# A change to a kernel

A Trainium2 kernel in raw Bass. Each change is traced through the code before it is run; then its result is given, and at the end why.

## The inputs

From the reference program:

~~~python
kernel_name = 'mk_cond_resid_d4_seqx_r4_557a2e'
~~~

The reference program's inputs, by name, type and shape:

~~~text
x: float32 [8, 256, 256]
itok_B_0_2: int32 [8]
fside_Bx8_0: float32 [8, 8]
condB_sharedgateprob: float32 [8]
itok_B_0_8: int32 [8]
itok_B_0_7: int32 [8]
L0_cond_expert_wi: float32 [4, 256, 1024]
L0_cond_expert_wo: float32 [4, 1024, 256]
L0_cond_share_wi: float32 [3, 256, 1024]
L0_cond_share_wo: float32 [3, 1024, 256]
L0_cond_gate_vecs: float32 [3, 4]
L0_cond_gate_w1: float32 [1024, 256]
L0_cond_gate_w2: float32 [256, 4]
L1_cond_Wg: float32 [8, 256, 1024]
L1_cond_Wu: float32 [8, 256, 1024]
L1_cond_Wd: float32 [8, 1024, 256]
L1_cond_Sg: float32 [256, 1024]
L1_cond_Su: float32 [256, 1024]
L1_cond_Sd: float32 [1024, 256]
L2_cond_W1: float32 [10, 256, 64]
L2_cond_b1: float32 [10, 64]
L2_cond_W2: float32 [10, 64, 256]
L2_cond_b2: float32 [10, 256]
L2_cond_gamma: float32 [10, 256]
L2_cond_beta: float32 [10, 256]
L3_cond_weight: float32 [8, 256, 256]
L3_cond_bias: float32 [8, 256]
~~~

## The kernel

This version passes the check below. Parts that the changes do not touch are left out, as marked.

~~~python
import math
import concourse.bass as bass
from concourse import mybir
from contextlib import ExitStack
B, S, D, F = 8, 256, 256, 1024
P = 128
DT = D // P
FT = F // P
NB = 4
BLK = B * S // NB
NSH = 3
NE1 = 9
# ... lines 13 to 17 left out
L0_ALL = NB * L0_STEPS
EX_CH = L0_STEPS // 2
# ... lines 20 to 26 left out
PAIRS = FT // 2
NSS = NS * 2 * PAIRS
GU_AT = [0, 1, 3, 4]
D_AT = [2, 2, 5, 5]
L1_CH = 6
# ... lines 32 to 46 stand in the diff
def gu_at(p):
    return 2 * p - 2
def dn_at(p):
    return 2 * p - 1
def stream_table():
    t = [("first", 0), ("first", 1)] + [("plain", o) for o in range(PLAIN0)]
    t += [("expert", q) for q in range(NB * EX_CH)]
# ... lines 54 to 56 left out
def build(nc, xT_d, sh_d, ex_d, l1_d, types_d, types_row_d, gvec_d, gw1_d, gw2_d, prob_d, sgate_d, w1_d, w2_d, b1_d, cols_d, w3_d, bias_d, ident_d, out_d):
# ... lines 58 to 78 left out
    xh = place("x_hi", [P, DT, B * S], f32r)
    xl = place("x_lo", [P, DT, B * S], f32r)
    acc = place("shared_sums", [P, NSH, DT, BLK], f32)
    gw1 = place("gate_w1", [P, 8, D], f32)
    hid = place("hidden", [P, 2, 2, BLK], f32r)
# ... lines 84 to 111 left out
    xt = [place("x_sums0", [P, 2, 4, BLK], f32r, over="weights"),
          place("x_sums1", [P, 2, 4, BLK], f32r, over="shared_sums")]
    gu = [place(f"gate_up{s}", [P, 2, 2, 7 * P], f32r, over="weights", skip=16 * K1 + SLOT * s) for s in range(PAIRS)]
    dn = [place(f"down{s}", [P, 2, 2, D], f32r, over="weights", skip=16 * K1 + SLOT * s + 14 * K1) for s in range(PAIRS)]
    xs = [place(f"x_sum_tiles{j}", [P, 4, BLK], f32, over=f"x_sums{j}", skip=8 * K1) for j in range(2)]
# ... lines 117 to 144 left out
    diag = place("rstd_diag", [P, 4, P], f32, over="shared_sums", skip=4 * B * D)
# ... lines 146 to 149 left out
    var = place("variance", [P, 4], f32, over="shared_sums", skip=small + 224)
    rstd = place("rstd", [P, 4], f32, over="shared_sums", skip=small + 256)
# ... lines 152 to 157 left out
    sq = place("squares", [P, DT, BLK], f32, over="raw", skip=4096)
# ... lines 159 to 161 left out
    with ctx:
# ... lines 163 to 166 left out
        up_ps = bank("up", 4)
# ... lines 168 to 172 left out
        first_hi, first_lo = sem("first_hi"), sem("first_lo")
        x_in = [sem(f"x_in{b}") for b in range(NB)]
# ... lines 175 to 198 left out
        chain = sem("dve_chain")
# ... lines 200 to 202 left out
        w2_centered, b2_sum, b2_done = sem("w2_centered"), sem("b2_sum"), sem("b2_done")
        l2_up, l2_hid, l2_down = sem("l2_up"), sem("l2_hid"), sem("l2_down")
        var_done = sem("var_done")
        centered, sq_low, sq_high = sem("centered"), sem("sq_low"), sem("sq_high")
# ... lines 207 to 210 left out
        hid_relu, sq_first = sem("hid_relu"), sem("sq_first")
# ... lines 212 to 220 left out
        w_sum, xt_sum, xt_hi, xt_lo = sem("w_sums"), sem("x_sums"), sem("x_sums_hi"), sem("x_sums_lo")
# ... lines 222 to 224 left out
        def x_block_of(j, i):
            return slice((2 * j + i) * BLK, (2 * j + i + 1) * BLK)
        def gate_ps(tb):
            return sums[0]
        def ex_slot(n):
            return slice(n // 2 % 2 * S, (n // 2 % 2 + 1) * S)
        def last_steps(step, hooks):
            for T in range(40):
                job = T // FT
                step(T, *LAST_JOBS[job])
                for h in hooks.get(T, []):
                    h()
        def placed(stages):
            hooks = {}
            for name in STAGES:
                for u in range(len(WHEN)):
                    if name in stages and name in WHEN[u]:
# ... lines 242 to 248 stand in the diff
        END = len(LAST_JOBS) - 1
        SUMMED = 3
        END_B = B - 1
        beta_at, split_at = slice(S, S + P), slice(0, S)
# ... lines 253 to 267 left out
        def x_of(g, i):
            return slice((2 * g + i) * BLK, (2 * g + i + 1) * BLK)
# ... lines 270 to 275 left out
        FIRST = [slice(0, 2 * P), slice(2 * P, 4 * P), slice(4 * P, CH)]
# ... lines 277 to 279 left out
        def _(sp):
            def chunk_free(key):
# ... lines 282 to 287 left out
                elif kind == "first":
                    sp.wait_ge(first_lo, (5, 7)[n])
# ... lines 290 to 302 left out
            load_chunk(("first", 1), sh_d[1])
# ... lines 304 to 313 left out
            for tb in range(NB):
                t = [sp.value_load(idx[0:1, 0, tb * 2 + i:tb * 2 + i + 1], min_val=0, max_val=2) for i in range(2)]
                t = [t[0], t[0] + 1, t[1], t[1] + 1]
                for q in range(EX_CH):
                    load_chunk(("expert", EX_CH * tb + q), ex_d[t[q // 4] * 4 + q % 4])
# ... lines 319 to 326 left out
            sp.wait_ge(x_mixed, NB)
# ... lines 328 to 340 left out
            for i in range(len(LAST_JOBS)):
                _, _, t, c, n = unit(i)
# ... lines 343 to 350 left out
        def _(pe):
# ... lines 352 to 355 left out
            def sh_product(out, a, b, v, first):
                wh, wl = (agu[a // 2 % 2][:, h, a % 2, b * P:(b + 1) * P] for h in range(2))
                vh, vl = v
                pe.matmul(out, wh, vh, start=first, stop=False, skip_group_check=True)
                pe.matmul(out, wh, vl, start=False, stop=False, skip_group_check=True)
                return pe.matmul(out, wl, vh, start=False, stop=True, skip_group_check=True)
            def plain_up(n):
                to, ss, f = n // 4, n // 2 % 2, n % 2
                w = lambda h, b: agu[0][:, h, ss, b * P:(b + 1) * P]
                out, t = up_ps[:, n % 4], x_of(0, to)
# ... lines 366 to 378 stand in the diff
                if n < 5:
                    pe.wait_ge(first_lo, (0, 4, 5, 5, 9)[n])
                if n >= 4:
                    pe.wait_ge(pl_lo, n - 3)
                for dt in range(DT):
                    b = ((0, 1), (3, 2))[f][dt]
                    last = product(out, w(0, b), w(1, b), xh[:, dt, t], xl[:, dt, t], dt == 0, dt == DT - 1)
                last.then_inc(pl_up, 1)
            def plain_down(n):
                to, ss, f = n // 4, n // 2 % 2, n % 2
                pe.wait_ge(pl_lo, n + 1)
                pe.wait_ge(first_lo, 6 + ss)
                for m in range(DT):
                    c = slice(m * P, (m + 1) * P)
# ... lines 393 to 395 left out
            def shared_up(a, part):
# ... lines 397 to 400 left out
                r11, r21, r22 = (xh[:, 0, t0], xl[:, 0, t0]), (xh[:, 1, t0], xl[:, 1, t0]), (xh[:, 1, t1], xl[:, 1, t1])
                x1, x2, x3, x4 = ((axt[g][:, 0, n], axt[g][:, 1, n]) for n in range(4))
                fresh = a in (2, 12)
                if part == "first":
# ... lines 405 to 418 left out
                if part == "second":
# ... lines 420 to 422 left out
                    sh_product(A, a, 4, x2, False).then_inc(sh_a[z], 1)
# ... lines 424 to 435 left out
            def shared_down(a, d):
# ... lines 437 to 443 left out
                for m in range(DT):
                    c = slice(m * P, (m + 1) * P)
# ... lines 446 to 448 left out
            def shared_slot(a):
                if a > 3:
                    shared_up(a, "first")
# ... lines 452 to 458 left out
            def l0_up(tb, n):
# ... lines 460 to 468 left out
                if f % 2 == 0:
                    pe.wait_ge(exin_lo, q + 1 + tb * EX_CH)
# ... lines 471 to 476 left out
            def l0_down(tb, n):
# ... lines 478 to 489 left out
                if f % 2 == 0:
                    pe.wait_ge(exout_lo, q + 1 + tb * EX_CH)
# ... lines 492 to 537 left out
            def pair_down(k, d):
# ... lines 539 to 543 left out
                if s == 0 and d < 2:
                    pe.wait_ge(sum_taken, NB * NJ + 2 * (2 * e + j) - 1 + to)
                    if k == 0 and to:
                        pe.wait_ge(gate_shift, NB)
# ... lines 548 to 558 left out
            def pair_up(e, j, s):
# ... lines 560 to 562 left out
                x1, x2, x3, x4 = ((xt[j][:, 0, i], xt[j][:, 1, i]) for i in range(4))
# ... lines 564 to 575 left out
                def second_products(m):
                    pe.wait_ge(q_done[m], 3 * k + 1)
                    block_product(A[m], s, m, 4, x2, False).then_inc(a_done[m], 1)
# ... lines 579 to 606 left out
                if fresh:
                    pe.wait_ge(xt_lo, 4 * j + 3)
# ... lines 609 to 613 left out
                if fresh:
                    pe.wait_ge(xt_lo, 4 * j + 4)
# ... lines 616 to 642 left out
            def last_down(n, N):
                pe.wait_ge(hid_lo, L0_ALL + n + 1)
                job, f = n // FT, n % FT
                if f == 0:
                    if job:
                        pe.wait_ge(x2_done, DT * job)
                    else:
                        pe.wait_ge(sum_taken, NB * NJ + 4 * NS - 1)
# ... lines 651 to 657 left out
            def b2_stage():
                pe.wait_ge(cols_full, 16 * B)
                pe.wait_ge(sum_taken, NB * NJ + 4 * NS)
                pe.matmul(unit_ps[0][:, 1, 0:DT * B], ones[:], cols[:, :, 0:DT], start=True, stop=True).then_inc(b2_sum, 1)
            def l2_up_stage(i):
                b0, nb, t0, c0, n = unit(i)
                pe.wait_ge(w_lo, PLAIN0 + L1_CH * NE1 + b0 + nb)
# ... lines 665 to 679 left out
            def mean_part(i, m):
                b0, nb, t0, c0, n = unit(i)
# ... lines 682 to 686 left out
            def mean_stage(i):
                b0, nb, t0, c0, n = unit(i)
# ... lines 689 to 705 left out
            def l2_down_stage(i):
                b0, nb, t0, c0, n = unit(i)
# ... lines 708 to 726 left out
            def var_stage(i):
                b0, nb, t0, c0, n = unit(i)
                pe.wait_ge(sq_low, i + 1)
                pe.wait_ge(sq_high, i + 1)
# ... lines 731 to 735 left out
            def rstd_stage(i):
                b0, nb, t0, c0, n = unit(i)
# ... lines 738 to 741 left out
            def l3_stage(i, part):
                b0, nb, t0, c0, n = unit(i)
# ... lines 744 to 773 left out
            def x_part(i, q):
                b0, nb, t0, c0, n = unit(i)
# ... lines 776 to 783 left out
            def scaled_part(i):
                b0, nb, t0, c0, n = unit(i)
# ... lines 786 to 837 left out
        def _(act):
# ... lines 839 to 843 left out
            def mixed_hi(tb):
                act.wait_ge(x_mixed, tb)
                sl = slice((tb - 1) * BLK, tb * BLK)
                A(xh[:, :, sl], x[:, :, sl], ACT.Copy).then_inc(x_hi, 1)
# ... lines 848 to 892 left out
            def x_in_hi(b):
                act.wait_ge(x_in[b], 16)
                A(xh[:, :, b * BLK:(b + 1) * BLK], x[:, :, b * BLK:(b + 1) * BLK], ACT.Copy).then_inc(xin_hi, 1)
# ... lines 896 to 899 left out
            def vec_exp():
                act.wait_ge(softp, 1)
                A(gp[:], gp[:], ACT.Exp, scale=10.0).then_inc(softe, 1)
# ... lines 903 to 998 left out
            def l0_block(tb, hooks):
                for n in range(L0_STEPS):
# ... lines 1001 to 1006 left out
                    A(hid[:, n % 2, 0, ex_slot(n)], up_ps[:, n % 4, 0:S], ACT.Relu).then_inc(hid_hi, 1)
# ... lines 1008 to 1021 left out
            def xt_hi_part(j, i):
                act.wait_ge(xt_sum, 4 * j + i + 1)
                A(xt[j][:, 0, i], xs[j][:, i], ACT.Copy).then_inc(xt_hi, 1)
# ... lines 1025 to 1061 left out
            for tb in range(1, NB - 1):
# ... lines 1063 to 1065 left out
            l0_block(NB - 1, hooks)
# ... lines 1067 to 1082 left out
            def pair_tiles(e, j, s):
# ... lines 1084 to 1115 left out
                if k == 3:
                    mixed_hi(NB)
# ... lines 1118 to 1131 left out
                        pair_tiles(e, j, s)
            tile_hi(NSS - 1, 3)
            def last_tile(n, N):
                f = n % FT
                act.wait_ge(up_done, L0_ALL + n + 1)
# ... lines 1137 to 1142 stand in the diff
                else:
                    act.wait_ge(d_done, 4 * (NSS - 1) + n + 1)
                A(hi[:, f % 2, 0:N], cu[:, f % 2, 0:N], ACT.Copy).then_inc(hid_hi, 1)
            def late_hi(b):
# ... lines 1147 to 1151 left out
                A(w1r[:, b, 0], raw[:, s, 512:640], ACT.Copy)
                act.wait_ge(w2_centered, b + 1)
                A(w2[b][:, 0], raw[:, s, 640:896], ACT.Copy).then_inc(w_hi, 1)
            def unit_hi(ready, done, i, dt):
# ... lines 1156 to 1161 stand in the diff
                act.wait_ge(sq_high, i + 1)
                for b in range(b0, b0 + nb):
                    c = slice(b % 2 * S, (b % 2 + 1) * S)
                    for dt in range(DT):
                        last = A(y[:, dt, c], y[:, dt, c], ACT.Copy, scale=cols[:, b, 2 + dt:3 + dt])
                last.then_inc(y_scaled, 1)
            def hid_hi_stage(i):
                b0, nb, t0, c0, n = unit(i)
# ... lines 1170 to 1175 left out
                for b in range(b0, b0 + nb):
                    c = slice(b % 2 * S, (b % 2 + 1) * S)
# ... lines 1178 to 1186 left out
            def diag_stage(i):
                b0, nb, t0, c0, n = unit(i)
                act.wait_ge(rstd_done, i + 1)
                for q in range(c0 // P, (c0 + n) // P):
                    last = A(diag[:, q], ident[:], ACT.Copy, scale=rstd[:, q:q + 1])
                last.then_inc(diag_done, 1)
            def beta_hi_part():
                act.wait_ge(l3_done, 2)
                for dt in range(DT):
                    A(xh[:, dt, beta_at], cols[:, END_B, 4 + dt:5 + dt].to_broadcast([P, P]), ACT.Copy).then_inc(beta_hi, 1)
            def split_hi_part(i):
                b0, nb, t0, c0, n = unit(i)
                for dt in range(DT):
                    act.wait_ge(centered, DT * i + dt + 1)
                    A(xh[:, dt, split_at], y[:, dt, c0:c0 + n], ACT.Copy,
                      scale=cols[:, b0, 2 + dt:3 + dt]).then_inc(split_hi, 1)
            def both_hi(ready, done, i):
                for dt in range(DT):
# ... lines 1205 to 1212 stand in the diff
            hooks[1] = [lambda: last_gate_up_hi(3)]
            hooks[2] = [lambda: last_down_hi(2)]
            last_steps(lambda T, tok, N: last_tile(T, N), hooks)
            for T in range(40, 60):
                for h in hooks.get(T, []):
                    h()
        @block.gpsimd
        def _(pool):
            def lo_part(dst, src, hi):
                return nc.gpsimd.tensor_tensor(dst, src, hi.bitcast(f32), ALU.subtract)
            def expert_lo(q):
                s = raw_slot(("expert", q))
                pool.wait_ge(exin_hi, q + 1)
                lo_part(exin[:, q % 2, 1], raw[:, s, 0:512], exin[:, q % 2, 0]).then_inc(exin_lo, 1)
            def mixed_lo(tb):
                pool.wait_ge(x_hi, tb)
                sl = slice((tb - 1) * BLK, tb * BLK)
                lo_part(xl[:, :, sl], x[:, :, sl], xh[:, :, sl]).then_inc(x_lo, 1)
            def mixed_lo_part(tb, dt):
                pool.wait_ge(x_hi, tb)
                sl = slice((tb - 1) * BLK, tb * BLK)
                last = lo_part(xl[:, dt, sl], x[:, dt, sl], xh[:, dt, sl])
                if dt == DT - 1:
                    last.then_inc(x_lo, 1)
            for dst, src in ((types, types_d), (gvec, gvec_d), (sg, sgate_d), (prob, prob_d), (gw2, gw2_d)):
                pool.dma_start(dst[:], src).then_inc(const_full, 16)
            G = nc.gpsimd.tensor_tensor
            def shared_sums(p):
# ... lines 1241 to 1249 left out
                G(s1, l21, l22, ALU.add).then_inc(sh_sum, 1)
                pool.wait_ge(sh_sum, 4 * p - 3)
                G(s2, s1, l11, ALU.subtract).then_inc(sh_sum, 1)
                G(s3, l11, l21, ALU.subtract).then_inc(sh_sum, 1)
                pool.wait_ge(sh_sum, 4 * p - 2)
                G(s4, l12, s2, ALU.subtract).then_inc(sh_sum, 1)
            def shared_up_lo(p):
# ... lines 1257 to 1259 left out
                for m in range(2):
                    lo_part(agu[r][:, 1, m, 0:3 * P], src[:, m, 0:3 * P], agu[r][:, 0, m, 0:3 * P])
                    last = lo_part(agu[r][:, 1, m, 3 * P:7 * P], aws[r][:, m, 3 * P:7 * P], agu[r][:, 0, m, 3 * P:7 * P])
                last.then_inc(w_lo, 1)
            def shared_down_lo(p):
                key = ("plain", dn_at(p))
                pool.wait_ge(w_hi, dn_at(p) + 1)
                for i in range(2):
                    t = adn[(2 * p + i) % 4]
                    last = lo_part(t[:, 1].rearrange("p f n -> p (f n)"), raw[:, raw_slot(key), i * 512:(i + 1) * 512],
                                   t[:, 0].rearrange("p f n -> p (f n)"))
                last.then_inc(w_lo, 1)
            def shared_x_sum(gr, i):
                a, b = x_of(gr, 0), x_of(gr, 1)
                x1, x2, x3, x4 = (axs[gr][:, n] for n in range(4))
# ... lines 1275 to 1281 left out
                (lambda: G(x1, x[:, 0, b], x[:, 0, a], ALU.subtract), lambda: G(x2, x[:, 1, b], x1, ALU.subtract),
                 lambda: G(x3, x[:, 1, b], x[:, 0, b], ALU.subtract),
                 lambda: G(x4, x[:, 1, a], x2, ALU.subtract))[i]().then_inc(sxt_sum, 1)
            def shared_x_lo(gr, i):
                pool.wait_ge(sxt_hi, 4 * gr + i + 1)
                lo_part(axt[gr][:, 1, i], axs[gr][:, i], axt[gr][:, 0, i]).then_inc(sxt_lo, 1)
            def x_sum(j, i):
                a, b = x_block_of(j, 0), x_block_of(j, 1)
                x1, x2, x3, x4 = (xs[j][:, n] for n in range(4))
                if i in (1, 3):
                    pool.wait_ge(xt_sum, 4 * j + (i + 1) // 2)
# ... lines 1293 to 1301 stand in the diff
                G(x1, x[:, 0, b], x[:, 0, a], ALU.subtract).then_inc(xt_sum, 1)
                pool.wait_ge(xt_sum, 4 * j + 1)
                G(x2, x[:, 1, b], x1, ALU.subtract).then_inc(xt_sum, 1)
                G(x3, x[:, 1, b], x[:, 0, b], ALU.subtract).then_inc(xt_sum, 1)
                pool.wait_ge(xt_sum, 4 * j + 2)
                G(x4, x[:, 1, a], x2, ALU.subtract).then_inc(xt_sum, 1)
            def x_sums_lo(j):
                for i in range(4):
                    pool.wait_ge(xt_hi, 4 * j + i + 1)
                    lo_part(xt[j][:, 1, i], xs[j][:, i], xt[j][:, 0, i]).then_inc(xt_lo, 1)
            def weight_sums(e, s):
# ... lines 1313 to 1322 left out
                G(s1, l21, l22, ALU.add).then_inc(w_sum, 1)
                pool.wait_ge(w_sum, base + 1)
                G(s2, s1, l11, ALU.subtract).then_inc(w_sum, 1)
                G(s3, l11, l21, ALU.subtract).then_inc(w_sum, 1)
                pool.wait_ge(w_sum, base + 2)
                G(s4, l12, s2, ALU.subtract).then_inc(w_sum, 1)
            def gate_up_lo(e, s):
# ... lines 1330 to 1332 left out
                for m in range(2):
                    lo_part(gu[s][:, 1, m, 0:3 * P], src[:, m, 0:3 * P], gu[s][:, 0, m, 0:3 * P])
                    last = lo_part(gu[s][:, 1, m, 3 * P:7 * P], ws[s][:, m, 3 * P:7 * P], gu[s][:, 0, m, 3 * P:7 * P])
                last.then_inc(w_lo, 1)
            def halves_lo(o, dst):
                pool.wait_ge(w_hi, o + 1)
                src = raw[:, raw_slot(("plain", o))].rearrange("p (m n) -> p m n", m=2)
                for m in range(2):
                    last = lo_part(dst[m][1], src[:, m], dst[m][0])
# ... lines 1342 to 1350 left out
            def early_sum(s, n):
# ... lines 1352 to 1358 left out
                if n == 0:
                    G(s1, l21, l22, ALU.add).then_inc(w_sum, 1)
                    G(s3, l11, l21, ALU.subtract).then_inc(w_sum, 1)
                else:
                    pool.wait_ge(w_sum, 4 * s + 1)
                    G(s2, s1, l11, ALU.subtract).then_inc(w_sum, 1)
                    pool.wait_ge(w_sum, 4 * s + 3)
                    G(s4, l12, s2, ALU.subtract).then_inc(w_sum, 1)
            def early_up_lo(s, n):
# ... lines 1368 to 1370 left out
                if n < 2:
                    lo_part(gu[s][:, 1, m, 0:3 * P], src[:, m, 0:3 * P], gu[s][:, 0, m, 0:3 * P])
                else:
                    last = lo_part(gu[s][:, 1, m, 3 * P:7 * P], ws[s][:, m, 3 * P:7 * P], gu[s][:, 0, m, 3 * P:7 * P])
                    if n == 3:
                        last.then_inc(w_lo, 1)
            def early_down_lo(n):
                o = PLAIN0 + D_AT[0]
                pool.wait_ge(w_hi, o + 1)
                last = lo_part(dn[n][:, 1].rearrange("p f n -> p (f n)"), l1_src(o)[:, n * 512:(n + 1) * 512],
# ... lines 1381 to 1399 left out
            AFTER = {2: load_gate, 3: lambda: early_sum(0, 0), 4: lambda: early_sum(0, 1),
                     5: lambda: early_sum(1, 0), 6: lambda: early_sum(1, 1)}
            for n in range(4):
                AFTER[9 + n] = lambda n=n: early_up_lo(0, n)
# ... lines 1404 to 1412 stand in the diff
                for d in range(4):
                    pool.wait_ge(sh_down[d], NA - 2)
                x_sum(0, 0)
# ... lines 1416 to 1432 stand in the diff
                gate_up_lo(e, 2)
                if e:
                    weight_sums(e, 3)
                gate_up_lo(e, 3)
                if e == 0:
                    pool.wait_ge(x_experts, 2)
                    last_block = slice((NB - 1) * BLK, NB * BLK)
                    G(x[:, :, last_block], x[:, :, last_block], xl[:, :, last_block].bitcast(f32), ALU.add).then_inc(x_low_added, 1)
                down_lo(e, 2)
                if e == 0:
                    pool.wait_ge(x_mixed, NB)
                    x_sums(1)
                    mixed_lo(NB)
                    x_sums_lo(1)
# ... lines 1447 to 1459 left out
            def w3_plus_one(b):
                s = raw_slot(("plain", PLAIN0 + L1_CH * NE1 + b))
                pool.wait_ge(raw_full[s], late_fill(b))
                for dt in range(DT):
                    w = raw[:, s, dt * (D + P):dt * (D + P) + P]
                    last = G(w, w, ident[:], ALU.add)
                last.then_inc(w3_added, 1)
            def late_lo(b):
# ... lines 1468 to 1470 left out
                lo_part(w3[b][:, 1], raw[:, s, 0:512], w3[b][:, 0])
                lo_part(w1r[:, b, 1], raw[:, s, 512:640], w1r[:, b, 0])
                lo_part(w2[b][:, 1], raw[:, s, 640:896], w2[b][:, 0]).then_inc(w_lo, 1)
            def row_sum(i):
                b0, nb, t0, c0, n = unit(i)
                pool.wait_ge(x2_done, DT * (i + 1))
                if i > 1:
                    pool.wait_ge(xs_lo, i - 1)
                else:
                    pool.wait_ge(w_lo, PLAIN0 + L1_CH * NE1 + B)
                G(xst[:], x[:, 0, t0:t0 + n], x[:, 1, t0:t0 + n], ALU.add).then_inc(xs_sum, 1)
# ... lines 1482 to 1498 stand in the diff
                pool.wait_ge(var_eps, i + 1)
                G(rstd[:, q], var[:, q], mhalf[:, q], ALU.pow).then_inc(rstd_done, 1)
            pool.wait_ge(ident_full, 16)
            for b in range(B):
# ... lines 1503 to 1507 left out
            hooks = placed({"xs": row_sum, "square": square_lo_stage, "eps": rstd_stage})
            for T in range(60):
                for h in hooks.get(T, []):
                    h()
        @block.vector
        def _(dve):
# ... lines 1514 to 1519 left out
            def constants():
# ... lines 1521 to 1525 left out
                linked(V.tensor_scalar(omg[:], sg[:], -1.0, 1.0, ALU.mult, ALU.add))
                V.tensor_tensor(coef[:, 0:NE1 - 1, :], prob[:].rearrange("p b e -> p e b"),
                                omg[:].rearrange("p (o b) -> p o b", o=1).to_broadcast([P, NE1 - 1, B]), ALU.mult)
                V.tensor_copy(coef[:, NE1 - 1, :], sg[:]).then_inc(consts, 1)
            def expert_weights():
                dve.wait_ge(softe, 1)
                linked(V.tensor_reduce(gmax[:], gp[:], AX.X, ALU.add))
                linked(V.reciprocal(gmax[:], gmax[:]))
                linked(V.tensor_tensor(gp[:], gp[:], gmax[:].rearrange("p (t o) -> p t o", o=1).to_broadcast([P, 3, 4]),
                                       ALU.mult))
                for t in range(3):
                    dst = wab if t == 0 else wtmp
                    for s in range(2):
                        last = V.tensor_scalar(dst[:, s], typesf[:], float(t), gp[:, t, t + s:t + s + 1],
                                               ALU.is_equal, ALU.mult)
                    linked(last)
                    if t:
                        linked(V.tensor_tensor(wab[:], wab[:], wtmp[:], ALU.add))
# ... lines 1544 to 1552 left out
            def shared_added(a, i, ps):
                V.tensor_tensor(cg[:, i], ps, cg[:, i], ALU.add).then_inc(sh_c[a % 2], 1)
# ... lines 1555 to 1560 left out
            def x_in_lo(b):
                dve.wait_ge(xin_hi, 4 - b)
                sl = slice(b * BLK, (b + 1) * BLK)
                V.tensor_tensor(xl[:, :, sl], x[:, :, sl], xh[:, :, sl].bitcast(f32), ALU.subtract).then_inc(xin_lo, 1)
            first_lo_part(first_hi, 1, agu[0][:, 1, 0, FIRST[0]], raw[:, 0, FIRST[0]], agu[0][:, 0, 0, FIRST[0]], first_lo)
            for n, (dt, to) in enumerate(((0, 0), (1, 0))):
                first_lo_part(first_hi, 2 + n, xl[:, dt, x_of(0, to)], x[:, dt, x_of(0, to)], xh[:, dt, x_of(0, to)], first_lo)
            first_lo_part(first_hi, 4, agu[0][:, 1, 0, FIRST[1]], raw[:, 0, FIRST[1]], agu[0][:, 0, 0, FIRST[1]], first_lo)
            first_lo_part(first_hi, 5, agu[0][:, 1, 1, 0:4 * P], raw[:, 0, FIRST[2]], agu[0][:, 0, 1, 0:4 * P], first_lo)
# ... lines 1570 to 1573 left out
            def first_down_lo(i):
                flat = lambda h: adn[i][:, h].rearrange("p f n -> p (f n)")
                first_lo_part(first_hi, 6 + i, flat(1), raw[:, 1, i * 512:(i + 1) * 512], flat(0), first_lo)
# ... lines 1577 to 1626 left out
            def l0_take(tb, jj):
# ... lines 1628 to 1631 left out
                if s == 0:
                    V.tensor_scalar(ex, pair[:, :, 0:S], w, None, ALU.mult).then_inc(sum_taken, 1)
                else:
                    dve.wait_ge(sum_taken, NJ * tb + jj)
                    V.scalar_tensor_tensor(ex, pair[:, :, 0:S], w, ex, ALU.mult, ALU.add).then_inc(sum_taken, 1)
# ... lines 1637 to 1690 left out
            def l0_block(tb):
                for n in range(L0_STEPS):
# ... lines 1693 to 1700 left out
                    V.scalar_tensor_tensor(hid[:, n % 2, 1, ex_slot(n)], up_ps[:, n % 4, 0:S], 0.0,
                                           hid[:, n % 2, 0, ex_slot(n)].bitcast(f32), ALU.max, ALU.subtract).then_inc(hid_lo, 1)
# ... lines 1703 to 1732 left out
            def added(m, i, ps):
                t = (cg[:, RING[i]], cu[:, i])[m]
                V.tensor_tensor(t, ps, t, ALU.add).then_inc(c_done[m], 1)
            def gated_tile(k, i, up):
                dve.wait_ge(sil_done, 4 * k + i + 1)
                V.tensor_tensor(cu[:, i], up, cg[:, RING[i]], ALU.mult).then_inc(gat_done, 1)
# ... lines 1739 to 1741 left out
            def pair_tiles(e, j, s):
# ... lines 1743 to 1748 left out
                if k:
                    if k == 1:
                        gate_shifted(NB)
                    tile_lo(k - 1, 3)
                else:
                    l0_take(NB - 1, NJ - 1)
# ... lines 1755 to 1760 left out
                if k == 1:
                    gate_probs(NB)
# ... lines 1763 to 1779 left out
                if k == 0:
                    gate_hidden(NB)
# ... lines 1782 to 1800 left out
            def last_take(job, tok, N):
                e = NE1 - 1
                dve.wait_ge(down_done, L0_ALL + FT * (job + 1))
                for dt in range(DT):
                    for h in range(N // S):
                        xb = x[:, dt, tok + h * S:tok + (h + 1) * S]
                        b = tok // S + h
                        last = V.scalar_tensor_tensor(xb, sums[1][:, dt, h * S:(h + 1) * S],
                                                      coef[:, e, b:b + 1], xb, ALU.mult, ALU.add)
                    last.then_inc(x2_done, 1)
            def last_tile(n, N):
                f = n % FT
                uu = up_ps[:, 2 + f % 2, :] if N == BLK else up_ps[:, f % 2, S:2 * S]
                dve.wait_ge(silu_done, n + 1)
# ... lines 1815 to 1820 stand in the diff
                dve.wait_ge(hid_hi, L0_ALL + n + 1)
                V.tensor_tensor(lo[:, f % 2, 0:N], cu[:, f % 2, 0:N], hi[:, f % 2, 0:N].bitcast(f32),
                                ALU.subtract).then_inc(hid_lo, 1)
                if f == 0 and n:
                    last_take(n // FT - 1, *LAST_JOBS[n // FT - 1])
            def center_w2(b):
# ... lines 1827 to 1832 stand in the diff
            def center_b2():
                V.tensor_scalar(minus_mean[:], ones[:], -1.0 / D, None, ALU.mult)
                dve.wait_ge(b2_sum, 1)
                linked(V.tensor_reduce(b2s[:], unit_ps[0][:, 1, 0:DT * B].rearrange("p (b t) -> p b t", t=DT), AX.X, ALU.add))
                V.scalar_tensor_tensor(b2c[:], b2s[:].rearrange("p (b t) -> p b t", t=1).to_broadcast([P, B, DT]),
                                       -1.0 / D, cols[:, :, 0:DT], ALU.mult, ALU.add).then_inc(b2_done, 1)
            def both_lo(ready, done, i):
                b0, nb, t0, c0, n = unit(i)
                for dt in range(DT):
                    dve.wait_ge(ready, DT * i + dt + 1)
                    V.tensor_tensor(xl[:, dt, t0:t0 + n], x[:, dt, t0:t0 + n], xh[:, dt, t0:t0 + n].bitcast(f32),
                                    ALU.subtract).then_inc(done, 1)
            def hid_stage(i):
                b0, nb, t0, c0, n = unit(i)
                c = slice(c0, c0 + n)
                if i != END:
# ... lines 1849 to 1851 left out
                    for dt in range(DT):
                        last = V.tensor_tensor(y[:, dt, c], x[:, dt, t0:t0 + n], unit_ps[i][:, 1, c], ALU.add)
# ... lines 1854 to 1856 left out
            def res_stage(i):
                b0, nb, t0, c0, n = unit(i)
# ... lines 1859 to 1863 left out
                for dt in range(DT):
                    for b in range(b0, b0 + nb):
                        c = slice(b % 2 * S, (b % 2 + 1) * S)
                        xc = x[:, dt, b * S:(b + 1) * S] if i == END else y[:, dt, c]
                        last = V.scalar_tensor_tensor(y[:, dt, c], unit_ps[i][:, dt, c], b2c[:, b, dt:dt + 1],
                                                      xc, ALU.add, ALU.add)
                    last.then_inc(centered, 1)
            def square_stage(i):
                b0, nb, t0, c0, n = unit(i)
# ... lines 1873 to 1878 stand in the diff
                qs = slice(c0 // P, (c0 + n) // P)
                V.tensor_scalar(var[:, qs], unit_ps[i][:, 1, qs], 1.0 / D, 1e-5, ALU.mult, ALU.add).then_inc(var_eps, 1)
            def norm_stage(i):
                b0, nb, t0, c0, n = unit(i)
                c = slice(c0, c0 + n)
                dve.wait_ge(y_scaled, i + 1)
                dve.wait_ge(rstd_bc, i + 1)
                for dt in range(DT):
                    V.tensor_tensor(y[:, dt, c], unit_ps[i][:, 1, c], y[:, dt, c], ALU.mult).then_inc(normed, 1)
            def add_stage(i):
                b0, nb, t0, c0, n = unit(i)
                for dt in range(DT):
                    dve.wait_ge(normed, DT * i + dt + 1)
                    for b in range(b0, b0 + nb):
                        c = slice(b % 2 * S, (b % 2 + 1) * S)
                        xb = x[:, dt, b * S:(b + 1) * S]
                        last = V.scalar_tensor_tensor(xb, xb, cols[:, b, 4 + dt:5 + dt], y[:, dt, c], ALU.add, ALU.add)
                    last.then_inc(x3_done, 1)
            def beta_lo_part():
                dve.wait_ge(l3_done, 2)
                for dt in range(DT):
                    dve.wait_ge(beta_hi, dt + 1)
                    V.tensor_tensor(xl[:, dt, beta_at], cols[:, END_B, 4 + dt:5 + dt].to_broadcast([P, P]),
                                    xh[:, dt, beta_at].bitcast(f32), ALU.subtract).then_inc(beta_lo, 1)
            def split_lo_part(i):
                b0, nb, t0, c0, n = unit(i)
                for dt in range(DT):
                    dve.wait_ge(split_hi, dt + 1)
                    V.scalar_tensor_tensor(xl[:, dt, split_at], y[:, dt, c0:c0 + n], cols[:, b0, 2 + dt:3 + dt],
                                           xh[:, dt, split_at].bitcast(f32), ALU.mult, ALU.subtract).then_inc(split_lo, 1)
            def base_stage(i):
                b0, nb, t0, c0, n = unit(i)
                dve.wait_ge(stored[i % 2], 32 * (i // 2))
                dve.wait_ge(small_full, 16 * late_small)
                for part in range(2):
                    dve.wait_ge(part_done, part + 1)
                    V.tensor_tensor(ostage[:, i % 2, c0 // P + part], part_ps[:, part], biasb[:, b0], ALU.add).then_inc(base_done, 1)
            def final_stage(i):
                b0, nb, t0, c0, n = unit(i)
                dve.wait_ge(rstd_done, i + 1)
                for part in range(2):
# ... lines 1920 to 1922 left out
                    V.scalar_tensor_tensor(ostage[:, i % 2, q], scaled_ps[:, part], rstd[:, q:q + 1],
                                           ostage[:, i % 2, q], ALU.mult, ALU.add).then_inc(out_ready, 1)
            def out_stage(i, part):
                b0, nb, t0, c0, n = unit(i)
# ... lines 1927 to 1932 left out
                V.tensor_tensor(ostage[:, i % 2, q:q + half],
                                unit_ps[i][:, part, 0:half * D].rearrange("p (q n) -> p q n", q=half),
                                biasb[:, b:b + 1].to_broadcast([P, half, D]), ALU.add).then_inc(out_ready, 1)
            hooks = placed({"x2": lambda i: both_lo(x2_hi, x2_lo, i), "x3l": lambda i: both_lo(x3_hi, x3_lo, i),
                            "hid": hid_stage, "res": res_stage, "square": square_stage, "eps": eps_stage,
# ... lines 1938 to 1943 stand in the diff
            hooks.setdefault(9, []).append(center_b2)
            last_steps(lambda T, tok, N: last_tile(T, N), hooks)
            for T in range(40, 60):
                if T == 42:
                    last_take(4, *LAST_JOBS[4])
                for h in hooks.get(T, []):
# ... lines 1950 to 2005 left out
~~~

## The check

Each version is built for the chip and then run in the instruction-level simulator with its race detector on. The run must end, and the outputs must be finite and agree with the reference within bounds. A version can fail by a data race, a semaphore race, a deadlock, NaN or inf, wrong values, a read of memory that it has not written, or a refusal by the build. The simulator fills memory that was never written with NaN and refuses most reads of bytes that still belong to an earlier tile.

## Change 1, to the kernel above

~~~diff
--- before.py
+++ after.py
@@ -32,15 +32,18 @@
 SLOT = 18 * 1024
 TILES = [(0, 0), (1, 1), (1, 0), (0, 1)]
 RING = [0, 1, 2, 0]
-STAGES = ["x2", "xs", "up", "mean", "hid", "down", "res", "square", "scale", "var", "eps", "diag", "rstd",
+STAGES = ["x2", "xs", "up", "mean", "within", "hid", "down", "res", "square", "scale", "var", "eps", "diag", "rstd",
           "norm", "add", "x3", "x3l", "l3a", "outa", "l3b", "outb"]
 WHEN = [dict(zip(STAGES, at)) for at in (
-    (9, 10, 11, 11, 11, 12, 12, 12, 13, 13, 13, 13, 14, 14, 14, 15, 15, 16, 16, 17, 18),
-    (17, 18, 19, 19, 19, 20, 20, 20, 21, 21, 21, 21, 22, 22, 22, 23, 23, 24, 25, 25, 26),
-    (25, 26, 27, 28, 28, 30, 30, 30, 31, 32, 32, 33, 34, 34, 35, 35, 36, 38, 38, 39, 39),
-    (34, 34, 35, 35, 35, 37, 37, 37, 38, 38, 38, 39, 41, 43, 43, 45, 45, 46, 48, 46, 50))]
+    (9, 10, 11, 11, 11, 11, 12, 12, 12, 13, 13, 13, 13, 14, 14, 14, 15, 15, 16, 16, 17, 18),
+    (17, 18, 19, 19, 19, 19, 20, 20, 20, 21, 21, 21, 21, 22, 22, 22, 23, 23, 24, 25, 25, 26),
+    (25, 26, 27, 28, 28, 28, 30, 30, 30, 31, 32, 31, 32, 34, 34, 35, 35, 36, 38, 38, 39, 39),
+    (34, 34, 35, 35, 35, 35, 37, 37, 37, 38, 39, 39, 40, 41, 43, 43, 45, 45, 46, 48, 46, 50))]
 for u in (0, 3):
     del WHEN[u]["xs"]
+for u in (1, 2, 3):
+    del WHEN[u]["within"]
+del WHEN[0]["hid"]
 WHEN += [{"x2": 42, "up": 43, "hid": 44, "down": 45, "res": 46, "square": 46, "split": 47, "var": 47, "eps": 49,
           "scaled": 48, "base": 51, "final": 52, "beta": 41}]
 STAGES += ["split", "beta", "scaled", "base", "final"]
@@ -242,7 +245,7 @@
                         hooks.setdefault(WHEN[u][name], []).append((u, STAGES.index(name), stages[name]))
             return {T: [lambda f=f, u=u: f(u) for u, _, f in sorted(v, key=lambda c: c[:2])] for T, v in hooks.items()}
         def late_step(b):
-            return b + 3
+            return b + 3 if b < 6 else b + 2
         def unit(u):
             t, n = LAST_JOBS[u]
             return t // S, n // S, t, t % BLK, n
@@ -366,13 +369,13 @@
                 if n == 0:
                     pe.wait_ge(first_hi, 2)
                     pe.matmul(out, w(0, 0), xh[:, 0, t], start=True, stop=False)
+                    pe.wait_ge(first_lo, 1)
+                    pe.matmul(out, w(1, 0), xh[:, 0, t], start=False, stop=False)
+                    pe.wait_ge(first_lo, 2)
+                    pe.matmul(out, w(0, 0), xl[:, 0, t], start=False, stop=False)
                     pe.wait_ge(first_hi, 3)
                     pe.matmul(out, w(0, 1), xh[:, 1, t], start=False, stop=False)
-                    pe.wait_ge(first_lo, 1)
-                    for dt in range(DT):
-                        pe.matmul(out, w(1, dt), xh[:, dt, t], start=False, stop=False)
-                    pe.wait_ge(first_lo, 2)
-                    pe.matmul(out, w(0, 0), xl[:, 0, t], start=False, stop=False)
+                    pe.matmul(out, w(1, 1), xh[:, 1, t], start=False, stop=False)
                     pe.wait_ge(first_lo, 3)
                     pe.matmul(out, w(0, 1), xl[:, 1, t], start=False, stop=True).then_inc(pl_up, 1)
                     return
@@ -1137,6 +1140,8 @@
                 if n >= 2:
                     act.wait_ge(gated_done, n - 1)
                 A(cg[:, f % 2, 0:N], up_ps[:, f % 2, 0:N], ACT.Silu).then_inc(silu_done, 1)
+                for h in within.get(n, []):
+                    h()
                 act.wait_ge(gated_done, n + 1)
                 if n >= 2:
                     act.wait_ge(down_done, L0_ALL + n - 1)
@@ -1156,6 +1161,13 @@
                 b0, nb, t0, c0, n = unit(i)
                 act.wait_ge(ready, DT * i + dt + 1)
                 A(xh[:, dt, t0:t0 + n], x[:, dt, t0:t0 + n], ACT.Copy).then_inc(done, 1)
+            def first_square(i):
+                if i >= SUMMED:
+                    return
+                b0, nb, t0, c0, n = unit(i)
+                c = slice(c0, c0 + n)
+                act.wait_ge(centered, DT * i + 1)
+                A(sq[:, 0, c], y[:, 0, c], ACT.Square).then_inc(sq_first, 1)
             def scale_stage(i):
                 b0, nb, t0, c0, n = unit(i)
                 act.wait_ge(sq_low, i + 1)
@@ -1205,8 +1217,10 @@
                     unit_hi(ready, done, i, dt)
             hooks = placed({"x2": lambda i: both_hi(x2_done, x2_hi, i), "x3": lambda i: both_hi(x3_done, x3_hi, i),
                             "xs": row_sum_hi, "scale": scale_stage, "split": split_hi_part, "hid": hid_hi_stage,
+                            "square": first_square,
                             "diag": diag_stage})
-            for b in range(B):
+            within = placed({"within": hid_hi_stage})
+            for b in reversed(range(B)):
                 hooks.setdefault(late_step(b), []).insert(0, lambda b=b: late_hi(b))
             hooks.setdefault(24, []).append(beta_hi_part)
             hooks[0] = [lambda: last_gate_up_hi(2)]
@@ -1293,9 +1307,6 @@
                 (lambda: G(x1, x[:, 0, b], x[:, 0, a], ALU.subtract), lambda: G(x2, x[:, 1, b], x1, ALU.subtract),
                  lambda: G(x3, x[:, 1, b], x[:, 0, b], ALU.subtract),
                  lambda: G(x4, x[:, 1, a], x2, ALU.subtract))[i]().then_inc(xt_sum, 1)
-            def x_sum_lo(j, i):
-                pool.wait_ge(xt_hi, 4 * j + i + 1)
-                lo_part(xt[j][:, 1, i], xs[j][:, i], xt[j][:, 0, i]).then_inc(xt_lo, 1)
             def x_sums(j):
                 a, b = x_block_of(j, 0), x_block_of(j, 1)
                 x1, x2, x3, x4 = (xs[j][:, i] for i in range(4))
@@ -1404,9 +1415,8 @@
                 AFTER[13 + n] = lambda n=n: early_up_lo(1, n)
             for n in range(2):
                 AFTER[17 + n] = lambda n=n: early_down_lo(n)
-            for tb in range(1, NB - 1):
-                for dt in range(DT):
-                    AFTER[EX_CH * (tb + 1) + (6 if tb == 1 else 9) + dt] = lambda tb=tb, dt=dt: mixed_lo_part(tb, dt)
+            for dt in range(DT):
+                AFTER[2 * EX_CH + 6 + dt] = lambda dt=dt: mixed_lo_part(1, dt)
             LAST_BLOCK = EX_CH * (NB - 1)
             def first_x_sum():
                 pool.wait_ge(x_mixed, 2)
@@ -1416,17 +1426,17 @@
             AFTER[LAST_BLOCK + 5] = first_x_sum
             for i in range(1, 4):
                 AFTER[LAST_BLOCK + 5 + i] = lambda i=i: x_sum(0, i)
-            for i in range(4):
-                AFTER[LAST_BLOCK + 11 + i] = lambda i=i: x_sum_lo(0, i)
             for q in range(NB * EX_CH):
                 expert_lo(q)
                 if q in AFTER:
                     AFTER[q]()
-            mixed_lo(NB - 1)
+            x_sums_lo(0)
+            mixed_lo(NB - 2)
             for e in range(NS):
                 weight_sums(e, 2)
                 if e == 0:
                     weight_sums(e, 3)
+                    mixed_lo(NB - 1)
                     pool.wait_ge(gate_shift, NB)
                     G(gexp[:].rearrange("p b c -> p (b c)"), ebase[:].to_broadcast([P, 8]),
                       gexp[:].rearrange("p b c -> p (b c)"), ALU.pow).then_inc(gate_exp, 1)
@@ -1482,17 +1492,12 @@
                 pool.wait_ge(xs_hi, i)
                 lo_part(xsr[i // 2][:, 1], xst[:], xsr[i // 2][:, 0]).then_inc(xs_lo, 1)
             def square_lo_stage(i):
+                if i < SUMMED:
+                    return
                 b0, nb, t0, c0, n = unit(i)
                 c = slice(c0, c0 + n)
                 pool.wait_ge(centered, DT * i + 1)
-                first = G(sq[:, 0, c], y[:, 0, c], y[:, 0, c], ALU.mult)
-                if i < SUMMED:
-                    first.then_inc(sq_first, 1)
-                    pool.wait_ge(sq_first, i + 1)
-                    pool.wait_ge(sq_high, i + 1)
-                    G(sq[:, 0, c], sq[:, 0, c], sq[:, 1, c], ALU.add).then_inc(sq_low, 1)
-                else:
-                    first.then_inc(sq_low, 1)
+                G(sq[:, 0, c], y[:, 0, c], y[:, 0, c], ALU.mult).then_inc(sq_low, 1)
             def rstd_stage(i):
                 b0, nb, t0, c0, n = unit(i)
                 q = slice(c0 // P, (c0 + n) // P)
@@ -1815,6 +1820,8 @@
                 if n == 0:
                     dve.wait_ge(lo_done, 4 * NSS)
                 V.tensor_tensor(cu[:, f % 2, 0:N], uu, cg[:, f % 2, 0:N], ALU.mult).then_inc(gated_done, 1)
+                for h in within.get(n, []):
+                    h()
                 if n == 1:
                     pair_take(NSS - 1, 0)
                     pair_take(NSS - 1, 1)
@@ -1827,6 +1834,8 @@
                 s = raw_slot(("plain", PLAIN0 + L1_CH * NE1 + b))
                 dve.wait_ge(raw_full[s], late_fill(b))
                 w = raw[:, s, 640:896]
+                if b:
+                    dve.wait_ge(w2_centered, b)
                 linked(V.tensor_reduce(w2s[:], w, AX.X, ALU.add))
                 V.scalar_tensor_tensor(w, w2s[:].to_broadcast([2 * A2, D]), -1.0 / D, w, ALU.mult,
                                        ALU.add).then_inc(w2_centered, 1)
@@ -1873,6 +1882,10 @@
                 c = slice(c0, c0 + n)
                 dve.wait_ge(centered, DT * (i + 1))
                 V.tensor_tensor(sq[:, 1, c], y[:, 1, c], y[:, 1, c], ALU.mult).then_inc(sq_high, 1)
+                if i < SUMMED:
+                    dve.wait_ge(sq_first, i + 1)
+                    dve.wait_ge(sq_high, i + 1)
+                    V.tensor_tensor(sq[:, 0, c], sq[:, 0, c], sq[:, 1, c], ALU.add).then_inc(sq_low, 1)
             def eps_stage(i):
                 b0, nb, t0, c0, n = unit(i)
                 dve.wait_ge(var_done, i + 1)
@@ -1938,6 +1951,7 @@
                             "norm": norm_stage, "add": add_stage,
                             "outa": lambda i: out_stage(i, 0), "outb": lambda i: out_stage(i, 1),
                             "split": split_lo_part, "base": base_stage, "final": final_stage})
+            within = placed({"within": hid_stage})
             for b in range(B):
                 hooks.setdefault(late_step(b) - 1, []).append(lambda b=b: center_w2(b))
             hooks.setdefault(24, []).append(beta_lo_part)
~~~

### Trace

1. Hunks in order.
 - `STAGES` gains "within"; the `WHEN` rows get 22 entries; unit 0 loses "hid", units 1 to 3 lose "within". Rows 2 and 3 also move var, eps and diag.
 - `late_step` pulls b=6 and b=7 one step earlier.
 - PE `plain_up(0)` reorders six matmuls into `up_ps`.
 - ACT and DVE `last_tile` call `within` hooks.
 - ACT gains `first_square`, writing `sq[:,0]` and raising `sq_first`. The late hooks are inserted in reverse.
 - Pool drops `x_sum_lo`. `mixed_lo(2)` and `mixed_lo(3)` move later, and `x_sums_lo(0)` is used.
 - Pool squares only units 3 and 4.
 - DVE `center_w2` gains a self wait. DVE `square_stage` adds the halves and raises `sq_low`.

2. Table lengths. `STAGES` has 22 names when zipped, and each of the four rows has 22 values.
 - Row 0 gives up 11, mean 11, within 11, down 12, res 12, square 12, scale 13, var 13, eps 13, diag 13.
 - Row 1 gives hid 19, down 20, square 20, var 21, eps 21.
 - Row 2 gives down, res and square 30, scale 31, var 32, eps 31, diag 32, rstd 34.
 - Row 3 gives square 37, scale 38, var 39, eps 39, diag 40, rstd 41.
 In row 2, eps (DVE) stands one step before var (PE), unlike every other row. Step 8 takes it up.

3. PE tile 0. Do the new waits cover the operands? The printed DVE lines give `first_lo` 1 = lo of `FIRST[0]` (columns 0:256, both b), 2 = `xl` dt 0, 3 = `xl` dt 1.
 - The `w(1,0)` product follows `first_lo` 1, and `w(0,0)` with `xl[:,0]` follows 2.
 - `w(0,1)` and `w(1,1)` with `xh[:,1]` follow `first_hi` 3.
 - The last product follows `first_lo` 3.
 The same six products are formed, one `start=True` first and one `stop=True` last. The sum is complete.

4. Late weights. `late_step` gives 3,4,5,6,7,8,8,9 for b=0..7.
 - On ACT, reversed `insert(0, …)` puts b=6 at 8 and then b=5 before it, so the order is 5, 6. Without `reversed` it would have been 6, 5, against the counts.
 - DVE appends at 2,3,4,5,6,7,7,8, also in order.
 - `center_w2(6)` at DVE step 7 needs its raw slot refilled. Even with two slots that needs only `late_hi(4)` at ACT step 7, whose tile needs DVE tile 7, already issued. No cycle.
 - The self wait `dve.wait_ge(w2_centered, b)` asks for b increments after exactly b were issued. It orders reuse of `w2s`.

5. Squares, unit 0. ACT waits `centered` ≥ 1 and writes `sq[:,0]`. DVE waits `centered` 2, writes `sq[:,1]`, waits `sq_first` 1 and `sq_high` 1, then adds into `sq[:,0]`.
 - Cycle? In DVE step 12, res sorts before square, so `centered` is raised first. ACT tile 12 needs `gated_done` 13, issued in DVE tile 12. ACT reaches its hook, so no cycle. Unit 2 at step 30 has the same shape.
 - Overwrite of PE's reads? Unit 1's ACT write waits `centered` 3, from DVE res at step 20. DVE passed `eps_stage(0)` at 13, which waits `var_done` 1. That closes it. Unit 2 waits `centered` 5, after eps(1). Pool's unit 3 write waits `centered` 7, after eps(2).
 - Does ACT `scale_stage` overwrite y too soon? It waits `sq_low` and `sq_high`, and `sq_low` follows `sq_first`.
 - `sq_low` now has two incrementing engines. DVE's third increment precedes eps(2), which needs `var_done` 3 and therefore PE's `sq_low` 3. Pool's fourth needs `centered` 7, later on DVE. No wait can be met by the wrong one.

6. `sq` lies over `raw` at byte 4096. `FIRST` makes CH 1024 floats, so this is slot 1: `sq[:,0]` on floats 0:512 and `sq[:,1]` on 512:1024. Pool's own order used to put its square after `late_lo`. Can ACT's write now meet a late read by Pool?
 - `late_lo` ends with `raw[:, s, 640:896]`, inside the `sq[:,1]` half. DVE writes that half after `centered` 2, so whatever orders that write after Pool's last read must already act there.
 - The res loop that raises `centered` 1 and 2 contains no wait, so any such order is taken before the loop and holds at `centered` 1 as well.
 - The waits themselves stand in left-out lines. The write is as ordered as DVE's is.
 Square on ACT takes fp32 SBUF in and out, which is legal. The Trainium skill's "ScalarE: Activation LUTs" says cheap functions fill every set and costly switches are placed by the compiler.

7. Pool moves. NB is 4. Parts for tb=1 stay at keys `2 * EX_CH + 6 + dt`. The tb=2 parts leave the expert loop.
 - `x_lo` still rises in order 1,2,3,4. `xt_lo` rises 1..4 from `x_sums_lo(0)`, each after its `xt_hi`.
 - Might PE wait for `x_lo` 2 inside expert block 3, which Pool must finish first? The gate weights are plain f32 (`gate_w1`), so the gate has no visible use of `xl`. The pair phase is the printed user of `xt_lo`. The actual `x_lo` waits are left out.
 - `mixed_lo(3)` follows two `weight_sums`. Block 2 belongs to the j=1 sums, whose `x_sums(1)` comes later still. `x_low_added` touches block 3 only. No cycle is visible.

8. Unit 2's eps. DVE finishes tile 31, then waits `var_done` 3, raised by PE's hook at step 32. Can PE reach it?
 - var(2) needs `sq_low` 3 and `sq_high` 3, both from DVE step 30.
 - PE's step itself is left out. If it runs up(32) and down(31), down needs `hid_lo` for 31, already given, and up(32) needs buffers freed by tile 30. PE arrives.
 - If it ran down(32), then `x2_done` 8 from DVE tile 32 would be needed, and the two would block.
 - DVE tile 1 issues `pair_take(NSS-1, …)`, needed by `last_down(0)` through `sum_taken`, after gated(1). So up(1) precedes down(0): down trails up by at least one. Whether the step is up(T), down(T-1) is not printed, but that is the natural reading.
 - ACT's diag(2) at 32 waits `rstd_done` 3 after its tile 32, which DVE serves after eps. No cycle.

9. "within" at tile 11. PE up(0) and mean(0) hooks run at 11, before down(11) under the same reading. ACT issues Silu 11 and then `hid_hi_stage(0)`. DVE issues gated 11, then `hid_stage(0)`, then the hi wait. Silu 11 precedes ACT's stage, so DVE's gate is fed. Both `within` dictionaries are bound before `last_steps`, and the closures take no argument. Unit 0 has no second "hid".

10. Weighing. Counts, increments and buffer reuse close. The riskiest new access is ACT's `sq[:,0]` write, closed against PE by `dve.wait_ge(var_done, i + 1)` before the next `centered`. The remaining doubt is a deadlock at eps(2) or within(0) if PE's hidden step trails less than assumed. The forecast is a pass.

Verdict before the run: it passes the check (chance of passing: 77 in 100).

### Result

The version passed the check. It also gave the right result on a Trainium2 chip.

## Why change 1 passed

A near version failed with a data race:

~~~text
RaceCondition: Single-core race (core 0)
WRITE(w2_sum_159) without proper synchronization with prior op READ(w2_sum_159) which is DVE instruction #1500, but this WRITE is only synchronized with DVE instructions through #1499.
Prior Instruction I-20194 : DVE TensorScalarPtr wait:S[dve_chain]>=73 out=[dt.float32@raw_50_set+640:[[4096, 128], [1, 256]]] in=[dt.float32@w2_sum_159_set:[[1, 128], [0, 256]], -0.00390625, dt.float32@raw_50_set+640:[[4096, 128], [1, 256]]] op0=AluOpType.mult reverse0=False op1=AluOpType.add reverse1=False apply_transpose=False is_tensor_scalar_addr=False is_scalar_tensor_tensor=True is_tensor_tensor_scan=False negate_second_output=False  update:S[w2_centered]++1
[cut]
~~~

From that version to this one:

~~~diff
--- before.py
+++ after.py
@@ -1835,4 +1835,6 @@
                 dve.wait_ge(raw_full[s], late_fill(b))
                 w = raw[:, s, 640:896]
+                if b:
+                    dve.wait_ge(w2_centered, b)
                 linked(V.tensor_reduce(w2s[:], w, AX.X, ALU.add))
                 V.scalar_tensor_tensor(w, w2s[:].to_broadcast([2 * A2, D]), -1.0 / D, w, ALU.mult,
~~~

The riskiest place is the reuse of `w2s` in `center_w2`. The new `late_step` gives `b + 3 if b < 6 else b + 2`, so b=5 and b=6 both yield 8. DVE hangs `center_w2` at `late_step(b) - 1`, and both therefore run at step 7, back to back. The second `V.tensor_reduce(w2s[:], ...)` overwrites the sums that the first `scalar_tensor_tensor` reads.

The near version's message names that kind of pair: a WRITE of `w2_sum_159` against a READ by a DVE TensorScalarPtr that raises `w2_centered`, with the write ordered only through #1499, one short of #1500. That the pair is b=5 and b=6 is likely; the message prints no b. The cure is `if b: dve.wait_ge(w2_centered, b)`: b increments have been issued by then, so the wait covers the last reader.

The kernel before the change has the same lines without the wait, but one `center_w2` per step. Between two of them `last_tile` raises `gated_done`, ACT waits for it before raising `hid_hi`, and DVE waits for `hid_hi`, which orders the next reduce behind the earlier read.

The rule that same-engine order on DVE needs a semaphore here comes from the message. The VectorE page states it for read-after-write only; for this write-after-read it measures nothing. The near version on a chip: not run.

The trace in hindsight. The forecast was right. Step 4 decided it: it lists DVE steps 2,3,4,5,6,7,7,8 and says the self wait "orders reuse of `w2s`". It does not say that the doubled 7 creates the need for it, and step 10 ranks the `sq[:,0]` write as riskiest instead. One detail of step 1 is false: it says that rows 2 and 3 both move var, eps and diag, but row 2 keeps var at 32 and moves only eps (32 to 31) and diag (33 to 32). Step 2 gives the right values, and the forecast does not rest on the slip. Step 6 (the waits themselves), step 7 (the `x_lo` waits) and steps 8 and 9 (PE's down trailing up by one) rested on left-out lines or a guess. The pass settles that eps(2) at 31 and within(0) at 11 do not deadlock, and that the moved `mixed_lo` calls and the `sq` write over `raw` raised no race in the simulator.

To carry over. When a schedule change puts two calls of a helper next to each other on DVE, check that its shared scratch tile has a wait on the last reader before the next write, since the work that used to stand between the calls may have supplied that order.
